# A change to a kernel

A Trainium2 kernel in Tile. Each change is traced through the code before it is run; then its result is given, and at the end why.

## The reference

~~~python
import numpy as np
import jax
import jax.numpy as jnp
def _softmax(x, axis=-1):
    return jax.nn.softmax(x, axis=axis)
def _gelu(x):
    return jax.nn.gelu(x, approximate=True)
def _silu(x):
    return jax.nn.silu(x)
def _sigmoid(x):
    return jax.nn.sigmoid(x)
def _layernorm(x, axis=-1, eps=1e-5):
    m = jnp.mean(x, axis=axis, keepdims=True)
    v = jnp.var(x, axis=axis, keepdims=True)
    return (x - m) / jnp.sqrt(v + eps)
def _scatter_add(tgt, idx, src, axis=0):
    return tgt.at[idx].add(src)
def _segment_sum(src, seg, n):
    return jax.ops.segment_sum(src, seg, n)
kernel_name = 'mk_adj_resnorm_d2_adj_512_ea45e1'
def setup_inputs(seed: int = 0):
    np.random.seed(seed)
    _w = jnp.asarray
    def _rec_inputs():
        import jax
        import jax.numpy as jnp
        _gk = jax.random.key(seed)
        x = -0.0005207 + 1.001 * jax.random.normal(jax.random.fold_in(_gk, 1), (3327, 512), jnp.float32)
        _a = jax.random.bernoulli(jax.random.fold_in(_gk, 2), 0.00120228, (3327, 3327))
        _a = jnp.logical_or(_a, jnp.swapaxes(_a, -1, -2))
        _a = jnp.logical_or(_a, jnp.eye(3327, dtype=bool))
        _af = _a.astype(jnp.float32)
        adj = _af
        return x, adj
    x, adj = _rec_inputs()
    def _L0_gnn_setup():
        import jax, jax.numpy as jnp
        import numpy as np
        N, F, H, FO = (4096, 512, 4, 128)
        NEG_INF = -10000000000.0
        LRELU_ALPHA = 0.2
        key = jax.random.key(seed)
        k_x, k_a, k_w, k_as, k_an = jax.random.split(key, 5)
        X = jax.random.normal(k_x, (N, F), dtype=jnp.float32)
        A = (jax.random.uniform(k_a, (N, N)) < 0.01).astype(jnp.float32)
        A = jnp.minimum(A + jnp.eye(N, dtype=jnp.float32), 1.0)
        W = jax.random.normal(k_w, (H, F, FO), dtype=jnp.float32) * 0.05
        b = jnp.zeros((H, FO), dtype=jnp.float32)
        a_self = jax.random.normal(k_as, (H, FO), dtype=jnp.float32) * 0.05
        a_neigh = jax.random.normal(k_an, (H, FO), dtype=jnp.float32) * 0.05
        return {'X': X, 'A': A, 'W': W, 'b': b, 'a_self': a_self, 'a_neigh': a_neigh}
    _L0_gnn_all = _L0_gnn_setup()
    _L0_gnn_in = {k: v for k, v in _L0_gnn_all.items() if k in ('W', 'b', 'a_self', 'a_neigh', )}
    del _L0_gnn_all
    def _L1_gnn_setup():
        import jax, jax.numpy as jnp
        import numpy as np
        N = 6144
        D_IN = 512
        D_OUT = 512
        DENSITY = 0.005
        key = jax.random.key(seed)
        ks = jax.random.split(key, 12)
        x = jax.random.normal(ks[0], (N, D_IN), dtype=jnp.float32)
        adj_a = (jax.random.uniform(ks[1], (N, N)) < DENSITY).astype(jnp.float32)
        adj_b = (jax.random.uniform(ks[2], (N, N)) < DENSITY).astype(jnp.float32)
        W_sa = jax.random.normal(ks[3], (D_IN, D_OUT), dtype=jnp.float32) * (1.414 / np.sqrt(D_IN + D_OUT))
        a_sa = jax.random.normal(ks[4], (1, 2 * D_OUT), dtype=jnp.float32) * (1.414 / np.sqrt(1 + 2 * D_OUT))
        stdv = 1.0 / np.sqrt(D_OUT)
        W_gcnb = jax.random.uniform(ks[5], (D_IN, D_OUT), minval=-stdv, maxval=stdv, dtype=jnp.float32)
        b_gcnb = jax.random.uniform(ks[6], (D_OUT,), minval=-stdv, maxval=stdv, dtype=jnp.float32)
        s = 1.0 / np.sqrt(2 * D_IN)
        Wa = jax.random.uniform(ks[7], (1, 2 * D_IN), minval=-s, maxval=s, dtype=jnp.float32)
        ba = jax.random.uniform(ks[8], (1,), minval=-s, maxval=s, dtype=jnp.float32)
        Wb = jax.random.uniform(ks[9], (1, 2 * D_IN), minval=-s, maxval=s, dtype=jnp.float32)
        bb = jax.random.uniform(ks[10], (1,), minval=-s, maxval=s, dtype=jnp.float32)
        return {'x': x, 'adj_a': adj_a, 'adj_b': adj_b, 'W_sa': W_sa, 'a_sa': a_sa, 'W_gcnb': W_gcnb, 'b_gcnb': b_gcnb, 'Wa': Wa, 'ba': ba, 'Wb': Wb, 'bb': bb}
    _L1_gnn_all = _L1_gnn_setup()
    _L1_gnn_in = {k: v for k, v in _L1_gnn_all.items() if k in ('W_sa', 'a_sa', 'W_gcnb', 'b_gcnb', 'Wa', 'ba', 'Wb', 'bb', )}
    del _L1_gnn_all
    return {
        "x": x,
        "adj": adj,
        "L0_gnn_W": _L0_gnn_in["W"],
        "L0_gnn_b": _L0_gnn_in["b"],
        "L0_gnn_a_self": _L0_gnn_in["a_self"],
        "L0_gnn_a_neigh": _L0_gnn_in["a_neigh"],
        "L1_gnn_W_sa": _L1_gnn_in["W_sa"],
        "L1_gnn_a_sa": _L1_gnn_in["a_sa"],
        "L1_gnn_W_gcnb": _L1_gnn_in["W_gcnb"],
        "L1_gnn_b_gcnb": _L1_gnn_in["b_gcnb"],
        "L1_gnn_Wa": _L1_gnn_in["Wa"],
        "L1_gnn_ba": _L1_gnn_in["ba"],
        "L1_gnn_Wb": _L1_gnn_in["Wb"],
        "L1_gnn_bb": _L1_gnn_in["bb"],
    }
def reference(x, adj, L0_gnn_W, L0_gnn_b, L0_gnn_a_self, L0_gnn_a_neigh, L1_gnn_W_sa, L1_gnn_a_sa, L1_gnn_W_gcnb, L1_gnn_b_gcnb, L1_gnn_Wa, L1_gnn_ba, L1_gnn_Wb, L1_gnn_bb):
    import jax
    import jax.numpy as jnp
    def _L0_gnn_ref(X, A, W, b, a_self, a_neigh):
        import jax, jax.numpy as jnp
        import numpy as np
        N, F, H, FO = (4096, 512, 4, 128)
        NEG_INF = -10000000000.0
        LRELU_ALPHA = 0.2
        feats = jnp.einsum('nf,hfo->hno', X, W)
        e_s = jnp.einsum('hno,ho->hn', feats, a_self)
        e_n = jnp.einsum('hno,ho->hn', feats, a_neigh)
        logits = e_s[:, :, None] + e_n[:, None, :]
        logits = jnp.where(logits > 0, logits, LRELU_ALPHA * logits)
        logits = logits + NEG_INF * (1.0 - A)[None, :, :]
        attn = jax.nn.softmax(logits, axis=-1)
        out = jnp.einsum('hnm,hmo->hno', attn, feats)
        out = out + b[:, None, :]
        out = jnp.transpose(out, (1, 0, 2)).reshape(X.shape[0], -1)
        return jax.nn.relu(out)
    def _L1_gnn_ref(x, adj_a, adj_b, W_sa, a_sa, W_gcnb, b_gcnb, Wa, ba, Wb, bb):
        import jax, jax.numpy as jnp
        import numpy as np
        N = 6144
        D_IN = 512
        D_OUT = 512
        DENSITY = 0.005
        type_sum_a = adj_a @ x
        type_sum_b = adj_b @ x
        attn_a = jax.nn.sigmoid(jnp.concatenate([type_sum_a, x], axis=1) @ Wa.T + ba)
        attn_b = jax.nn.sigmoid(jnp.concatenate([type_sum_b, x], axis=1) @ Wb.T + bb)
        h = x @ W_sa
        Hd = h.shape[1]
        s_left = h @ a_sa[0, :Hd]
        s_right = h @ a_sa[0, Hd:]
        scores = s_left[:, None] + s_right[None, :]
        e = jnp.where(adj_a != 0, jnp.exp(-jax.nn.leaky_relu(scores, 0.01)), 0.0)
        attn = e / (jnp.sum(e, axis=1, keepdims=True) + 1e-05)
        x_a = attn @ h
        x_b = adj_b @ (x @ W_gcnb) + b_gcnb
        return jax.nn.sigmoid(attn_a * x_a + attn_b * x_b)
    x = _layernorm(x + _L0_gnn_ref(x, adj, L0_gnn_W, L0_gnn_b, L0_gnn_a_self, L0_gnn_a_neigh), axis=-1)
    x = _layernorm(x + _L1_gnn_ref(x, adj, adj, L1_gnn_W_sa, L1_gnn_a_sa, L1_gnn_W_gcnb, L1_gnn_b_gcnb, L1_gnn_Wa, L1_gnn_ba, L1_gnn_Wb, L1_gnn_bb), axis=-1)
    return x
~~~

## The kernel

This version passes the check below. Parts that the changes do not touch are left out, as marked.

~~~python
from contextlib import ExitStack
import concourse.bass as bass
import concourse.tile as tile
from concourse import mybir
from concourse.masks import make_identity
from concourse._compat import with_exitstack
F32 = mybir.dt.float32
AF = mybir.ActivationFunctionType
ALU = mybir.AluOpType
AX = mybir.AxisListType
PSUM = bass.MemoryType.PSUM
P = 128
LN_EPS = 1e-5
I32 = mybir.dt.int32
BF16 = mybir.dt.bfloat16
BIG = 1e30
NEG = 1e10
NG = (12, 14)
S = 24
CAPS = (14, 12, 11, 10, 9, 9, 8, 8, 7, 6, 6, 5) + (14, 13, 11, 10, 10, 9, 9, 8, 8, 7, 7, 6, 5, 4)
STAIRS = (50, 30, 18, 11, 7, 5, 3, 2, 1, 1)
LW = 32
ND = 25
# ... lines 24 to 28 left out
GRP = 4
CH = 512
# ... lines 31 to 77 left out
):
    nc = tc.nc
    N, F = out.shape
    NP = x.shape[0]
    H, FO = a_self.shape
    KT = F // P
    NT = NP // P
    assert len(CAPS) == NT == sum(NG) and NP == N + 1
    HC = F // 2 + H
    ROW = F + 2 * H
    chunks = list(range(0, NP, CH))
    T0 = (0, NG[0])
    B = len(STAIRS)
    C0 = CAPS[0]
    assert sum(STAIRS) == P and C0 == CAPS[NG[0]] and C0 + B == S
    ctx.enter_context(tc.manual_schedule())
    const = ctx.enter_context(tc.tile_pool(name="const", bufs=1))
    dram = ctx.enter_context(tc.tile_pool(name="dram", bufs=1, space=bass.MemoryType.DRAM))
    table0 = dram.tile([NP, ROW], F32, name="table0")
# ... lines 97 to 122 left out
    no_step = const.tile([P, B], F32, name="no_step")
# ... lines 124 to 130 left out
    def row1(j):
        g, i = place(j)
        return x1[g][:, i, :]
    def slots(j):
        return S + 1 if j in T0 else CAPS[j] + 1
    p0 = tc.alloc_tile_pool(name="p0", bufs=1, side="right")
    psl = tc.alloc_tile_pool(name="psl", bufs=1, space=PSUM, side="right")
    pj = tc.alloc_tile_pool(name="pj", bufs=1, side="left")
    psf = tc.alloc_tile_pool(name="psf", bufs=2, space=PSUM, side="left")
    w0 = pj.tile([P, KT, 2, HC], F32, name="w0")
    nc.sync.dma_start(w0, W0)
    a_rows = []
    for s, a in enumerate((a_neigh, a_self)):
        a_row = pj.tile([P, F], F32, name=f"a_row{s}")
# ... lines 145 to 147 left out
    def load_x(i):
        if i < len(chunks):
            cw = min(CH, NP - chunks[i])
            xc = xcs[i] = pj.tile([P, KT, CH], F32, tag="xc", name=f"xc{i}", bufs=3)
            nc.sync.dma_start(xc[:, :, :cw], xB[i] if cw == CH else xL)
    halves = halves_of(NT)
    loaded = {}
    def load_adj(i):
        cw = min(CH, NP - chunks[i])
        for q, (a, b) in enumerate(pairs_of(NT)):
            at = p0.tile([P, 2, CH], F32, tag="at", name=f"at{i}_{a}", bufs=AT)
            nc.sync.dma_start(at[:, :, :cw], adjB[i, q] if cw == CH else adjL[q])
# ... lines 160 to 162 left out
    wsa0 = pj.tile([P, KT, F], F32, name="wsa0")
    nc.scalar.dma_start(wsa0, W_sa.rearrange("(k p) o -> p k o", p=P))
    asa_rows = []
    for s in range(2):
        a_row = pj.tile([P, F], F32, name=f"asa_row{s}")
# ... lines 168 to 175 left out
    pow2 = p0.tile([P, 4, 32], BF16, name="pow2")
    nc.gpsimd.memset(pow2, 0.0)
    pq = p0.tile([P, 8], I32, name="pq")
    nc.gpsimd.iota(pq, pattern=[[-16, 8]], base=0, channel_multiplier=1)
    inside = p0.tile([P, 8], F32, name="inside")
    nc.vector.tensor_scalar(inside, pq, 0, None, ALU.is_ge)
    upto = p0.tile([P, 8], F32, name="upto")
    nc.vector.tensor_scalar(upto, pq, 15, None, ALU.is_le)
    nc.vector.tensor_mul(inside, inside, upto)
    nc.vector.tensor_scalar(inside, inside, 256.0, None, ALU.mult)
# ... lines 186 to 189 left out
    less1 = p0.tile([P, P], BF16, name="less1")
    nc.vector.tensor_scalar(less1, ident, -1.0, None, ALU.mult)
    blk = p0.tile([P, 2], F32, name="blk")
    nc.gpsimd.iota(
        blk, pattern=[[P, 2]], base=0, channel_multiplier=1, allow_small_or_imprecise_dtypes=True
    )
    NM = max(NG)
    degs = p0.tile([P, ND, NM], F32, name="degs")
    nc.gpsimd.iota(
        degs, pattern=[[-1, ND], [0, NM]], base=ND - 1, channel_multiplier=0,
        allow_small_or_imprecise_dtypes=True,
    )
    before = p0.tile([P, P], F32, name="before")
    nc.gpsimd.memset(before, 1.0)
    nc.gpsimd.affine_select(
        before, before, pattern=[[1, P]], compare_op=ALU.is_gt, fill=0.0, base=0, channel_multiplier=-1
    )
    all1 = p0.tile([P, ND * NM], F32, name="all1")
    nc.gpsimd.memset(all1, 1.0)
    st = p0.tile([P, NT, LW], I32, name="st")
    nc.gpsimd.memset(st, 0)
    nc.gpsimd.iota(st[:, :, 0], pattern=[[P, NT]], base=0, channel_multiplier=1)
    for g, n in enumerate(NG):
        nc.gpsimd.iota(st[:, T0[g] : T0[g] + n, S + 1], pattern=[[P, n]], base=0, channel_multiplier=1)
    for s in range(2):
        for hh in range(2):
            prod = pj.tile([P, KT, 2, FO], F32, tag="prod", name=f"prod{s}_{hh}", bufs=4)
            (nc.vector, nc.gpsimd)[s].tensor_mul(
                prod,
                w0[:, :, hh, 0 : 2 * FO].rearrange("p k (h o) -> p k h o", h=2),
                a_rows[s][:, hh * 2 * FO : (hh + 1) * 2 * FO]
                .rearrange("p (k h o) -> p k h o", k=1, h=2)
                .to_broadcast([P, KT, 2, FO]),
            )
            nc.vector.tensor_reduce(w0[:, :, s, 2 * FO + 2 * hh : 2 * FO + 2 * hh + 2], prod, AX.X, ALU.add)
    zrow = pj.tile([1, ROW], F32, name="zrow")
# ... lines 226 to 234 stand in the diff
            for s in range(2):
                src = w[0:1, s * F : (s + 1) * F].rearrange("o (k p) -> p (o k)", p=P)
                nc.gpsimd.dma_start(v1[:, :, 3 * s + 1 + i], src)
    nc.gpsimd.dma_start(bias0, row_bcast(b0, F))
    nc.gpsimd.dma_start(bias_g, row_bcast(b_g, F))
    nc.gpsimd.dma_start(selves, diag)
    nc.gpsimd.memset(bias8, 0.0)
    nc.gpsimd.dma_start(bias8[:, 4:5], row_bcast(ba, 1))
    nc.gpsimd.dma_start(bias8[:, 5:6], row_bcast(bb, 1))
    for s in range(2):
        for k in range(KT):
            prod = pj.tile([P, F], F32, tag="prod1", name=f"sprod{s}_{k}", bufs=2)
# ... lines 247 to 250 left out
    in_step = p0.tile([P, P], F32, name="in_step")
    nc.gpsimd.memset(in_step, 1.0)
    nc.gpsimd.memset(no_step, 0.0)
    for b, n in enumerate(STAIRS):
        o = sum(STAIRS[:b])
        nc.gpsimd.tensor_copy(to_row[:, o : o + n], ident[:, :n])
        nc.gpsimd.affine_select(
            in_step[:, o : o + n], in_step[:, o : o + n], pattern=[[0, n]], compare_op=ALU.is_equal, fill=0.0,
            base=-b, channel_multiplier=1,
        )
        nc.gpsimd.affine_select(
            no_step[:, b : b + 1], no_step[:, b : b + 1], pattern=[[0, 1]], compare_op=ALU.is_ge, fill=-BIG,
            base=n - 1, channel_multiplier=-1,
        )
    deg = [p0.tile([P, n], F32, name=f"deg{i}") for i, n in enumerate(NG)]
    def features(t):
        i = t * P // CH
        xc = xcs[i]
        o = t * P - chunks[i]
        pf = psf.tile([P, 2, 512], F32, tag="pf", name=f"pf{t}")
        for k, hh in ((k, hh) for hh in range(2) for k in range(KT)):
            nc.tensor.matmul(
                pf[:, hh, :HC], xc[:, k, o : o + P], w0[:, k, hh, :], start=(k == 0), stop=(k == KT - 1)
# ... lines 274 to 284 stand in the diff
        t0 = chunks[i] // P
        return (t0, min(CH, NP - chunks[i]) // P, *place(t0))
    def make_codes(i):
        own0, nt = span(i)[:2]
        v = vs[i] = p0.tile([P, 2, CH], F32, tag="v", name=f"v{i}", bufs=2)
        for half, ms in enumerate(halves):
            pc = psl.tile([P, CH], F32, tag=f"pc{half}", name=f"pc{half}_{i}")
# ... lines 292 to 303 left out
            nc.scalar.activation(
                v[:w, half, : nt * P], pc[:w, : nt * P], AF.Identity, bias=blk[:w, half : half + 1]
            )
    def turn_codes(i):
        for j in range(span(i)[1]):
            if j % 2 == 0:
                two = psl.tile([P, 2, 2 * P], F32, tag="pv", name=f"pv{i}_{j}", bufs=2)
# ... lines 311 to 315 left out
    def top_codes(i):
        ent = ents[i] = p0.tile([P, 4, S], F32, tag="ent", name=f"ent{i}", bufs=2)
        for j in range(span(i)[1]):
            top8(nc, p0, ent[:, j, :], pvs[i, j][:, : P + widths[1]], P + widths[1], "v", f"{i}_{j}")
    def decode(i):
        _, nt, _, _ = span(i)
        ent = ents[i]
        bn = p0.tile([P, 4, S], I32, tag="bn", name=f"bn{i}")
        nc.vector.tensor_copy(bn[:, :nt], ent[:, :nt])
        nc.vector.tensor_scalar(bn[:, :nt], bn[:, :nt], 255, None, ALU.bitwise_and)
        code = codes_left[i] = p0.tile([P, 4, S], F32, tag="code", name=f"code{i}")
        nc.vector.tensor_sub(code[:, :nt], ent[:, :nt], bn[:, :nt])
        cand = cands[i] = p0.tile([P, 4, LEVELS, S], F32, tag="cand", name=f"cand{i}")
        bit = p0.tile([P, 4, S], F32, tag="bit", name=f"bit{i}")
        for lv in range(LEVELS):
            nc.vector.tensor_scalar(
                bit[:, :nt].bitcast(I32), code[:, :nt].bitcast(I32), 0x7F800000, None, ALU.bitwise_and
# ... lines 333 to 335 left out
    def pick(i):
# ... lines 337 to 339 left out
        key = p0.tile([P, 4, S], F32, tag="key", name=f"key{i}")
        for j in range(nt):
            top8(nc, p0, key[:, j, :], cands[i][:, j].rearrange("p l s -> p (l s)"), LEVELS * S, "c", t0 + j)
        nc.vector.tensor_scalar(ovf[:, t0 : t0 + nt, 2], key[:, :nt, S - 1], -255.0, None, ALU.add)
        some = p0.tile([P, 4, S], F32, tag="some", name=f"some{i}")
        nc.vector.tensor_scalar(some[:, :nt], key[:, :nt], 255.5, None, ALU.is_gt)
        nc.vector.tensor_reduce(deg[g][:, l0 : l0 + nt], some[:, :nt], AX.X, ALU.add)
        low = p0.tile([P, 4, S], I32, tag="low", name=f"low{i}")
        nc.vector.tensor_copy(low[:, :nt], key[:, :nt])
        nc.vector.tensor_scalar(low[:, :nt], low[:, :nt], 255, 4, ALU.bitwise_and, ALU.logical_shift_left)
        nc.vector.tensor_scalar(
            key[:, :nt].bitcast(I32), key[:, :nt].bitcast(I32), 23, None, ALU.logical_shift_right
        )
        nc.vector.tensor_add(low[:, :nt], low[:, :nt], key[:, :nt].bitcast(I32))
        nc.vector.scalar_tensor_tensor(
            some[:, :nt], low[:, :nt], float(-135 - N), some[:, :nt], ALU.add, ALU.mult
        )
        nc.vector.tensor_scalar(st[:, t0 : t0 + nt, 1 : S + 1], some[:, :nt], float(N), None, ALU.add)
    hot = {}
    def rank_a(g):
        n = NG[g]
        oh = p0.tile([P, ND * NM], F32, tag="oh", name=f"oh{g}")[:, : ND * n]
# ... lines 362 to 366 left out
    def rank_b(g):
# ... lines 368 to 370 left out
        tot = psl.tile([P, CH], F32, tag="pc0", name=f"tot{g}")
        nc.tensor.matmul(tot[:, :w], ones, oh, start=True, stop=True)
        pre = psl.tile([P, CH], F32, tag="pc1", name=f"pre{g}")
        nc.tensor.matmul(pre[:, :w], before, oh, start=True, stop=True)
        tots = p0.tile([P, ND * NM], F32, tag="tots", name=f"tots{g}")[:, :w]
        nc.vector.tensor_copy(tots, tot[:, :w])
        cum = p0.tile([P, ND * NM], F32, tag="cum", name=f"cum{g}")[:, :w]
        nc.vector.tensor_tensor_scan(cum, all1[:, :w], tots, 0.0, ALU.mult, ALU.add)
# ... lines 379 to 381 left out
        rk = p0.tile([P, NM], F32, tag="rk", name=f"rk{g}")
        nc.vector.tensor_reduce(rk[:, :n], cum.rearrange("p (v t) -> p t v", v=ND), AX.X, ALU.add)
        ranki = p0.tile([P, NM], I32, tag="ranki", name=f"ranki{g}", bufs=2)
# ... lines 385 to 397 left out
    def own_x(j):
        nc.gpsimd.indirect_dma_start(
            out=row1(j)[:, 0:F], out_offset=None, in_=x, in_offset=bass.IndirectOffsetOnAxis(ap=own(j), axis=0)
        )
    def covered():
        for g, n in enumerate(NG):
            past = over[:, T0[g] : T0[g] + n, :]
            nc.vector.scalar_tensor_tensor(past, srt[g][:, :, 1 : S + 1], N, past, ALU.is_lt, ALU.mult)
        bad = m0.tile([P, 4], F32, name="bad")
# ... lines 407 to 412 left out
        pb = psx.tile([P, B * H], F32, tag="pcol", name="pbad", bufs=2)
        nc.tensor.matmul(pb[:, 0:1], ones, bad[:, 3:4], start=True, stop=True)
        nc.vector.tensor_copy(flag, pb[0:1, 0:1])
    ts = iter(range(NT))
    def more(n):
        for _ in range(n):
            t = next(ts, None)
            if t is not None:
                features(t)
                later(3)
    def stairs_ready():
        both = psl.tile([P, 2, 2 * P], F32, tag="pv", name="stairs", bufs=2)
# ... lines 425 to 427 left out
        nc.vector.tensor_copy(step_of, both[:, 1, :B])
    def climb(g, pool, psum):
        of = pool.tile([P, B + H], F32, tag="of", name=f"of{g}")
        nc.vector.tensor_copy(of[:, :B], srt[g][:, 0, C0 + 1 : S + 1])
        nc.vector.tensor_copy(of[:, B:], srt[g][:, 0, S + 2 : S + 2 + H].bitcast(F32))
        nc.tensor.matmul(psum, to_row, of, start=True, stop=True)
        nc.vector.tensor_mul(of[:, :B], psum[:, :B], step_of)
        id_ = pool.tile([P, 1], F32, tag="id_", name=f"id_{g}")
        nc.vector.tensor_reduce(id_, of[:, :B], AX.X, ALU.add)
        nc.vector.tensor_copy(ids2[g], id_)
        nc.vector.tensor_copy(es2[g], psum[:, B:])
    NC0 = NG[0] * P // CH
    assert NG[0] * P % CH == 0
# ... lines 441 to 443 left out
    for i in range(len(chunks)):
        make_codes(i)
        more(1)
        if i == NC0:
            rankis[0] = rank_b(0)
            sort(0, rankis[0], nc.gpsimd)
        turn_codes(i)
        top_codes(i)
        decode(i)
# ... lines 453 to 464 stand in the diff
    pj.release()
    gp = ctx.enter_context(tc.tile_pool(name="gp", bufs=1))
    m0 = ctx.enter_context(tc.tile_pool(name="m0", bufs=2))
    ps = ctx.enter_context(tc.tile_pool(name="ps", bufs=1, space=PSUM))
    def gather(table, j):
        g, i = place(j)
        ahead = 0 if table is table1 else 1 + g
        c = CAPS[j] + ahead
# ... lines 473 to 476 left out
        for q0 in range(0, c + more, w):
            m = min(w, c - q0)
            buf = gp.tile([P, U, ROW], F32, tag="g", name=f"g_{nc.next_id()}", bufs=GB)
# ... lines 480 to 504 left out
    def to_nodes(pool, psum, name, cols):
        n = cols.shape[1]
        spread = pool.tile([P, B, n], F32, tag=f"spread{n}", name=f"spread_{name}")
        nc.vector.tensor_tensor(
            spread, step_of.rearrange("p (b o) -> p b o", o=1).to_broadcast([P, B, n]),
            cols.rearrange("p (o n) -> p o n", o=1).to_broadcast([P, B, n]), ALU.mult,
        )
        out = psum[:, : B * n]
        nc.tensor.matmul(out, to_node, spread.rearrange("p b n -> p (b n)"), start=True, stop=True)
        return out.rearrange("p (b n) -> p b n", b=B)
    def to_rows(pool, psum, name, weights):
        n = weights.shape[2]
        out = psum[:, : B * n]
        nc.tensor.matmul(out, to_row, weights.rearrange("p b n -> p (b n)"), start=True, stop=True)
        own_step = pool.tile([P, B, n], F32, tag=f"own_step{n}", name=f"own_step_{name}")
        nc.vector.tensor_tensor(
            own_step, out.rearrange("p (b n) -> p b n", b=B),
            step_of.rearrange("p (b o) -> p b o", o=1).to_broadcast([P, B, n]), ALU.mult,
        )
# ... lines 524 to 560 stand in the diff
    got, ws, accs, ws2 = {}, {}, {}, {}
    def weigh_a(j):
        c = slots(j)
        g, i = place(j)
        w = ws[j] = m0.tile([P, S + 1, H], F32, tag="w", name=f"w{j}", bufs=3)
        es = srt[g][:, i : i + 1, S + 2 : S + 2 + H].bitcast(F32)
        for s0, n, buf, o in got[j]:
            nc.vector.tensor_add(w[:, s0 : s0 + n, :], buf[:, o : o + n, F : F + H], es.to_broadcast([P, n, H]))
        if j in T0:
            logit = m0.tile([P, H], F32, tag="logit", name=f"logit{j}")
            nc.vector.tensor_add(logit, stair[j][:, F : F + H], es2[g])
            small = psx.tile([P, B * H], F32, tag="pcol", name=f"to_nodes{j}", bufs=2)
            nc.vector.tensor_tensor(
                w[:, C0 + 1 :, :], to_nodes(m0, small, f"n{j}", logit),
                no_step.rearrange("p (b o) -> p b o", o=1).to_broadcast([P, B, H]), ALU.add,
            )
        nc.vector.scalar_tensor_tensor(w[:, :c], w[:, :c], 0.2, w[:, :c], ALU.mult, ALU.max)
        mx = m0.tile([P, 1, H], F32, tag="mx", name=f"mx{j}")
# ... lines 579 to 581 left out
    def weigh_b(j):
        c, w = slots(j), ws[j]
        den = m0.tile([P, 1, H], F32, tag="den", name=f"den{j}")
# ... lines 585 to 587 left out
        if j in T0:
            small = psx.tile([P, B * H], F32, tag="pcol", name=f"to_rows{j}", bufs=2)
            ws2[j] = to_rows(m0, small, f"n{j}", w[:, C0 + 1 :, :])
    def attend(j):
        w = ws[j]
        acc = accs[j] = ps.tile([P, F], F32, tag="acc", name=f"acc{j}", bufs=2)
        nc.tensor.matmul(acc, ident, bias0, start=True, stop=False)
        for s0, n, buf, o in got[j]:
            for s in range(s0, s0 + n):
                gv = buf[:, o + s - s0, 0:F].rearrange("p (h o) -> p h o", h=H)
                if s % 3 == 2:
                    for h in range(H):
                        nc.scalar.activation(gv[:, h, :], gv[:, h, :], AF.Copy, scale=w[:, s, h : h + 1])
                else:
                    nc.vector.tensor_tensor(
                        gv, gv, w[:, s, :].rearrange("p (h o) -> p h o", o=1).to_broadcast([P, H, FO]), ALU.mult
                    )
                nc.tensor.matmul(
                    acc, ident, buf[:, o + s - s0, 0:F], start=False, stop=(s == CAPS[j] and j not in T0)
                )
        if j in T0:
            gv = stair[j][:, 0:F].rearrange("p (h o) -> p h o", h=H)
            nc.vector.tensor_tensor(
                gv, gv, ws2[j].rearrange("p (h o) -> p h o", o=1).to_broadcast([P, H, FO]), ALU.mult
            )
            nc.tensor.matmul(acc, to_node, stair[j][:, 0:F], start=False, stop=True)
    turned = {}
    def columns1(j):
# ... lines 616 to 624 stand in the diff
        turned[j] = pcol
    def columns3(j):
        nc.vector.tensor_copy(row1(j)[:, F : F + NCOL], turned[j])
    def publish(j, scale, shift):
        row = row1(j)[:, 0:F]
        nc.scalar.activation(row, row, AF.Identity, scale=scale, bias=shift)
        col = row1(j)[:, F : F + NCOL]
        t = m0.tile([P, NCOL], F32, tag="shifted", name=f"shifted{j}")
        nc.vector.scalar_tensor_tensor(t, v1sum, shift, bias8, ALU.mult, ALU.add)
        nc.vector.scalar_tensor_tensor(col, col, scale, t, ALU.mult, ALU.add)
        scatter("table1", table1[:, :], own(j), row1(j), N - 1)
    AHEAD = 3
    for i in range(AHEAD):
        got[order0[i]] = gather(table0, order0[i])
    sort(1, rankis[1], nc.sync)
    later(len(tasks))
    psl.release()
    p0.release()
    x1b = ctx.enter_context(tc.tile_pool(name="x1b", bufs=1, side="right"))
    x1[1] = x1b.tile([P, NG[1], ROW], F32, name="x1b")
    over = x1b.tile([P, NT, S], F32, name="over")
    psx = tc.alloc_tile_pool(name="psx", bufs=1, space=PSUM, side="right")
    psum = psx.tile([P, B * H], F32, tag="pcol", name="pv1sum", bufs=2)[:, :NCOL]
    for k in range(KT):
        nc.tensor.matmul(psum, ones, v1[:, k, :], start=(k == 0), stop=(k == KT - 1))
    nc.vector.tensor_copy(v1sum, psum)
# ... lines 651 to 680 stand in the diff
            climb(1, m0, psx.tile([P, B * H], F32, tag="pcol", name="climb1", bufs=2)[:, : B + H])
        if i == NG[0]:
            nc.vector.memset(over, 0.0)
            for j, c in enumerate(CAPS):
                if j in T0:
                    nc.vector.tensor_scalar(over[:, j, c:S], no_step, 0.0, None, ALU.is_lt)
                else:
                    nc.vector.memset(over[:, j, c:S], 1.0)
        if i + 1 < NT:
            weigh_a(order0[i + 1])
            weigh_b(order0[i + 1])
# ... lines 692 to 694 left out
    m1 = ctx.enter_context(tc.tile_pool(name="m1", bufs=2))
    ps1 = ctx.enter_context(tc.tile_pool(name="ps1", bufs=1, space=PSUM, side="right"))
# ... lines 697 to 700 left out
    by_len = sorted(range(NT), key=lambda j: CAPS[j])
    order, last, mid = by_len[:6], by_len[6:7], by_len[7:]
    half = len(mid) // 2
    short, long = mid[:half], mid[half:][::-1]
    long = [long[k] for k in (2, 0, 3, 1)] + long[4:]
    while short or long:
        order += long[:1] + short[:1]
        short, long = short[1:], long[1:]
    order += last
    ew, gates, sums, plain, proj, zs, stair_sum = {}, {}, {}, {}, {}, {}, {}
    def weights_a(j):
# ... lines 712 to 725 stand in the diff
        for i, (s0, n, g, _) in enumerate(got[j]):
            nc.vector.tensor_reduce(
                gate[:, 4 + 2 * i : 6 + 2 * i], g[:, :n, F + 1 : F + 3].rearrange("p s i -> p i s"), AX.X, ALU.add
            )
        parts = len(got[j])
        if j in T0:
            nc.vector.tensor_reduce(
                gate[:, 4 + 2 * parts : 6 + 2 * parts], cols[:, :, 1:3].rearrange("p b i -> p i b"), AX.X, ALU.add
            )
            parts += 1
        nc.vector.tensor_add(gate[:, 0:2], gate[:, 4:6], row1(j)[:, F + 4 : F + 6])
        for i in range(1, parts):
            nc.vector.tensor_add(gate[:, 0:2], gate[:, 0:2], gate[:, 4 + 2 * i : 6 + 2 * i])
        nc.scalar.activation(gate[:, 0:2], gate[:, 0:2], AF.Tanh, scale=0.5)
    def weights_b(j):
        c, e, gate = slots(j), ew[j], gates[j]
        nc.vector.tensor_scalar(gate[:, 2:3], gate[:, 2:3], 1e-5, None, ALU.add)
        nc.vector.tensor_scalar(gate[:, 0:2], gate[:, 0:2], 0.5, 0.5, ALU.mult, ALU.add)
        nc.vector.reciprocal(gate[:, 2:3], gate[:, 2:3])
        nc.vector.tensor_scalar(e[:, :c], e[:, :c], gate[:, 2:3], gate[:, 0:1], ALU.mult, ALU.mult)
        if j in T0:
# ... lines 747 to 753 stand in the diff
                if left:
                    got_.add(s0 + i)
                    left -= 1
        return got_
    def scaled_first(j):
        sw = sums[j] = m1.tile([P, F], F32, tag="sw", name=f"sw{j}")
        nc.scalar.activation(sw, row1(j)[:, 0:F], AF.Copy, scale=ew[j][:, 0:1])
        if j in T0:
            scaled = m1.tile([P, F], F32, tag="scaled", name=f"scaled{j}", bufs=1)
            nc.scalar.activation(scaled, stair[j][:, 0:F], AF.Copy, scale=ws2[j])
            stair_sum[j] = ps1.tile([P, F], F32, tag="stair", name=f"stair_sum{j}")
            nc.tensor.matmul(stair_sum[j], to_node, scaled, start=True, stop=True)
    def weighted(j, part):
        e, sw, two = ew[j], sums[j], paired(j)
        cut = max(two) + 2
        for s0, n, g, _ in got[j]:
            for i in range(n):
                s = s0 + i
                if (s < cut) != (part == 0):
                    continue
                nc.vector.scalar_tensor_tensor(sw, g[:, i, 0:F], e[:, s : s + 1], sw, ALU.mult, ALU.add)
# ... lines 775 to 778 left out
    def plain_sum(j, sums_of_two):
        two = paired(j)
        single, double = [(ident, row1(j)[:, 0:F])], []
        for s0, n, g, _ in got[j]:
            for i in range(n):
                if s0 + i - 1 in two:
                    double.append((ident, g[:, i, 0:F]))
                elif s0 + i not in two:
# ... lines 787 to 792 left out
        for i, (to, row) in enumerate(rows):
            nc.tensor.matmul(
                plain[j], to, row, start=(not sums_of_two and i == 0),
                stop=(sums_of_two and i == len(rows) - 1),
            )
    def turn(j, half):
        src = sums[j] if half == 0 else zs[j, "sp"]
        pt = (ps, ps1)[half].tile([P, KT, P], F32, tag="pt", name=f"pt{half}_{j}")
        for k in range(KT):
            nc.tensor.transpose(pt[:, k, :], src[:, k * P : (k + 1) * P], ident)
        sT = zs[j, half] = m1.tile([P, KT, P], F32, tag=f"sT{half}", name=f"sT{half}_{j}")
        nc.scalar.copy(sT, pt)
    def project(j, half):
        sT, wt = zs[j, half], (wsa, wg)[half]
        if half == 0:
            proj[j] = ps1.tile([P, F], F32, tag="po", name=f"po{j}", bufs=2)
# ... lines 809 to 822 stand in the diff
            got[at_(i + 3)] = gather(table1, at_(i + 3))
        if jp is not None:
            sp = zs[jp, "sp"] = m1.tile([P, F], F32, tag="sp", name=f"sp{jp}")
            nc.scalar.activation(sp, plain[jp], AF.Copy, scale=gates[jp][:, 1:2])
            turn(jp, 0)
            turn(jp, 1)
        if j is not None:
            plain_sum(j, False)
            weighted(j, 0)
        if jpp is not None:
# ... lines 833 to 838 stand in the diff
            plain_sum(j, True)
            weighted(j, 1)
        if jp is not None:
            project(jp, 1)
        if j1 is not None:
            weights_a(j1)
        if ready:
            k0, scale, shift = ready
            for k in range(k0, i - 2):
                z = zs[order[k]]
                nc.scalar.activation(
                    z, z, AF.Identity, scale=scale[:, k - k0 : k - k0 + 1], bias=shift[:, k - k0 : k - k0 + 1]
                )
                scatter("out", out, own(order[k]), z, N - 1)
# ... lines 853 to 864 stand in the diff
    tc: tile.TileContext,
    x: bass.AP,
    xT: bass.AP,
    adj: bass.AP,
    adjT: bass.AP,
    W0: bass.AP,
    b0: bass.AP,
# ... lines 872 to 882 left out
):
    nc = tc.nc
    N, F = x.shape
    H, _, FO = W0.shape
    KT = F // P
    NT = (N + P - 1) // P
    NFULL = N // P
    def rows(t):
        return min(P, N - t * P)
    def load_adjT(dst, t0, g, n0, nw):
# ... lines 893 to 897 left out
        else:
            assert g == 1
            load_rows(nc, dst[:, 0, :nw], adjT[t0 * P : N, n0 : n0 + nw], N - t0 * P)
    def groups(g):
        full = [(t, min(g, NFULL - t)) for t in range(0, NFULL, g)]
        return full + ([(NFULL, 1)] if NFULL < NT else [])
    const = ctx.enter_context(tc.tile_pool(name="const", bufs=1))
# ... lines 905 to 909 left out
    nc.vector.memset(eps, LN_EPS)
    nbig = const.tile([P, 1], F32, name="nbig")
    nc.vector.memset(nbig, -BIG)
# ... lines 913 to 919 left out
    ecol = const.tile([P, NT, 2 * H], F32, name="ecol")
    nc.vector.memset(ecol, 0.0)
    en02 = const.tile([P, NT, H], F32, name="en02")
    rcol = const.tile([P, NT, 2, H], F32, name="rcol")
    x1_pool = ctx.enter_context(tc.tile_pool(name="x1", bufs=1))
    x1 = x1_pool.tile([P, NT, F], F32, name="x1")
    def transpose_bcast(dst, col, nr):
        nc.tensor.transpose(dst, col.to_broadcast([nr, P]), ident[:nr, :nr])
    def normalise(pool, t0, tiles, stats):
# ... lines 929 to 933 left out
        for j, t in enumerate(tiles):
            if nr < P:
                nc.scalar.activation(rstd[: rows(t), j : j + 1], stats[: rows(t), j, 1:2], AF.Sqrt, bias=eps[: rows(t)])
        if nr == P:
            nc.scalar.activation(rstd[:, :nt], stats[:, :nt, 1], AF.Sqrt, bias=eps)
        nc.vector.reciprocal(rstd[:, :nt], rstd[:, :nt])
        for j, t in enumerate(tiles):
            r = rows(t)
            nc.vector.tensor_scalar(
                x1[:r, t, :], x1[:r, t, :], stats[:r, j, 0:1], rstd[:r, j : j + 1], ALU.subtract, ALU.mult
            )
    with tc.tile_pool(name="feats", bufs=1) as feats_pool:
        feats = feats_pool.tile([P, NT, F], F32, name="feats")
        with tc.tile_pool(name="p0", bufs=1) as p0, tc.tile_pool(name="p0s", bufs=2) as p0s, tc.tile_pool(
            name="p0ps", bufs=2, space=PSUM
        ) as ps0:
            w0 = p0.tile([P, KT, H, FO], F32, name="w0")
            for h in range(H):
                nc.sync.dma_start(w0[:, :, h, :], W0[h].rearrange("(k p) o -> p k o", p=P))
            v0 = p0.tile([P, KT, 2 * H], F32, name="v0")
            for s, a in enumerate((a_self, a_neigh)):
                a_row = p0s.tile([P, F], F32, tag="a_row", name=f"a_row{s}")
                nc.sync.dma_start(a_row, row_bcast(a, F))
                for k in range(KT):
                    prod = p0s.tile([P, H, FO], F32, tag="prod", name=f"prod{s}_{k}")
# ... lines 959 to 961 left out
            CH = 2 * P
            for c0 in range(0, N, CH):
# ... lines 964 to 966 left out
                for t in range(c0 // P, (c0 + cw + P - 1) // P):
                    r, o = rows(t), t * P - c0
                    pe = ps0.tile([P, 2 * H], F32, tag="pe", name=f"pe{t}")
                    pf = ps0.tile([P, F], F32, tag="pf", name=f"pf{t}")
# ... lines 971 to 985 left out
            MC = (N + NC3 - 1) // NC3
            for t in range(NT):
                r = rows(t)
                for c in range(NC3):
                    m0, mw = c * MC, min(MC, N - c * MC)
# ... lines 991 to 1008 left out
        NB, G = 512, 4
        with tc.tile_pool(name="m0", bufs=2) as m0p, tc.tile_pool(name="m0o", bufs=1, space=PSUM) as pso, tc.tile_pool(
            name="m0t", bufs=2, space=PSUM
        ) as pst:
            for n0 in range(0, N, NB):
                nw = min(NB, N - n0)
                tiles = list(range(n0 // P, (n0 + nw + P - 1) // P))
                rr = m0p.tile([P, 2, H, NB], F32, tag="rr", name=f"rr{n0}")
                for j, t in enumerate(tiles):
                    r = rows(t)
                    for s in range(2):
                        pt = pst.tile([P, H, P], F32, tag="pt", name=f"prr{t}_{s}")
# ... lines 1021 to 1025 left out
                for t0, g in groups(G):
# ... lines 1027 to 1030 left out
                    for t in range(t0, t0 + g):
# ... lines 1032 to 1046 left out
                        first, last = t == 0, t == NT - 1
# ... lines 1048 to 1061 left out
                stats = m0p.tile([P, 4, 2], F32, tag="stats", name=f"stats{n0}")
                for j, t in enumerate(tiles):
# ... lines 1064 to 1066 left out
                    pt = pst.tile([P, H, P], F32, tag="pt", name=f"po_t{t}")
# ... lines 1068 to 1079 left out
                    st6 = m0p.tile([P, 6], F32, tag="st6", name=f"st6_{t}")
# ... lines 1081 to 1091 left out
    with tc.tile_pool(name="p1", bufs=1) as p1, tc.tile_pool(name="p1s", bufs=2) as p1s, tc.tile_pool(
        name="p1ps", bufs=2, space=PSUM
    ) as ps1:
# ... lines 1095 to 1111 left out
        for t in range(NT):
            r = rows(t)
            pt = ps1.tile([P, KT, P], F32, tag="pt", name=f"x1t{t}")
            for k in range(KT):
                nc.tensor.transpose(pt[:, k, :r], x1[:r, t, k * P : (k + 1) * P], ident[:r, :r])
            xt1 = p1s.tile([P, KT, P], F32, tag="xt1", name=f"xt1_{t}")
# ... lines 1118 to 1121 left out
            for k in range(KT):
                first, last = k == 0, k == KT - 1
# ... lines 1124 to 1134 left out
    NB = NJ * P
    with tc.tile_pool(name="m1", bufs=2) as m1p, tc.tile_pool(name="m1o", bufs=1, space=PSUM) as pso, tc.tile_pool(
        name="m1t", bufs=2, space=PSUM
    ) as pst:
        for n0 in range(0, N, NB):
# ... lines 1140 to 1142 left out
            for j, t in enumerate(tiles):
                r = rows(t)
                pt = pst.tile([P, 2, P], F32, tag="pt", name=f"psr{t}")
# ... lines 1146 to 1152 left out
            for t0, g in groups(G):
                at = m1p.tile([P, G, NB], F32, tag="at", name=f"at{n0}_{t0}")
                load_adjT(at, t0, g, n0, nw)
                for t in range(t0, t0 + g):
# ... lines 1157 to 1166 left out
                    first, last = t == 0, t == NT - 1
# ... lines 1168 to 1178 left out
            stats = m1p.tile([P, 4, 2], F32, tag="stats", name=f"stats1_{n0}")
            for j, t in enumerate(tiles):
                r = rows(t)
                pd = pst.tile([P, 3], F32, tag="pt", name=f"pd1_{t}")
# ... lines 1183 to 1194 left out
                za = m1p.tile([P, F], F32, tag="za", name=f"za{t}")
# ... lines 1196 to 1202 left out
                st6 = m1p.tile([P, 6], F32, tag="st6", name=f"st6b_{t}")
# ... lines 1204 to 1209 left out
def gat_then_gated_gnn(tc, x, xT, xB, xL, adj, adjT, adjB, adjL, diag, xo, W0, W0B, b0, a_self, a_neigh, *rest):
    N = adj.shape[0]
    with tc.tile_pool(name="flag", bufs=1) as pool:
# ... lines 1213 to 1216 left out
def laid_out(x, adj, W0):
    import numpy as np
    F = x.shape[1]
    pad = -x.shape[0] % P
    xp = np.pad(x, [(0, pad), (0, 0)])
    NP = xp.shape[0]
    full = NP // CH * CH
# ... lines 1224 to 1226 left out
    H, _, FO = W0.shape
# ... lines 1228 to 1255 left out
def kernel(**inputs):
# ... lines 1257 to 1262 left out
    arrays, args = {}, {}
    for name, a in laid.items():
        a = np.ascontiguousarray(a)
        arrays[f"in_{name}"] = a
        args[name] = nc.dram_tensor(f"in_{name}", a.shape, mybir.dt.from_np(a.dtype), kind="ExternalInput").ap()
# ... lines 1268 to 1272 left out
~~~

## The check

Each version is built for the chip and then run in the instruction-level simulator with its race detector on. The run must end, and the outputs must be finite and agree with the reference within bounds. A version can fail by a data race, a semaphore race, a deadlock, NaN or inf, wrong values, a read of memory that it has not written, or a refusal by the build. The simulator fills memory that was never written with NaN and refuses most reads of bytes that still belong to an earlier tile. Tile gives a tile its slot at its first write; tiles of one tag take their slots in the order in which the code first writes them, while other ready work may be reordered; a deadlock over slots is found when the kernel is built.

## Change 1, to the kernel above

~~~diff
--- before.py
+++ after.py
@@ -226,9 +226,11 @@
     nc.gpsimd.memset(zrow, 0.0)
     nc.gpsimd.memset(zrow[:, F : F + 1], BIG)
     nc.gpsimd.dma_start(table1[N:NP, :], zrow)
-    nrow = pj.tile([1, ROW], F32, name="nrow")
-    nc.gpsimd.memset(nrow, 0.0)
-    nc.gpsimd.memset(nrow[:, F : F + H], -BIG)
+    pad = p0.tile([P, 1], F32, name="pad")
+    nc.gpsimd.memset(pad, 0.0)
+    nc.gpsimd.affine_select(
+        pad, pad, pattern=[[0, 1]], compare_op=ALU.is_ge, fill=-BIG, base=P - 2, channel_multiplier=-1
+    )
     nc.gpsimd.memset(v1, 0.0)
     with nc.allow_non_contiguous_dma(reason="four vectors of 512, onto partitions"):
         for i, w in enumerate((Wa, Wb)):
@@ -274,11 +276,12 @@
             )
         row = pj.tile([P, ROW], F32, tag="row", name=f"row{t}", bufs=4)
         nc.scalar.copy(row[:, 0:F].rearrange("p (h o) -> p h o", h=2), pf[:, :, 0 : F // 2])
-        nc.scalar.copy(row[:, F:ROW].rearrange("p (h o) -> p h o", h=2), pf[:, :, F // 2 : HC])
+        nc.scalar.activation(
+            row[:, F:ROW].rearrange("p (h o) -> p h o", h=2), pf[:, :, F // 2 : HC], AF.Identity,
+            bias=pad if t == NT - 1 else 0.0,
+        )
         nc.scalar.copy(st[:, t, S + 2 : S + 2 + H].bitcast(F32), pf[:, 1, F // 2 : HC])
         nc.gpsimd.dma_start(table0[t * P : (t + 1) * P, :], row)
-        if t == NT - 1:
-            nc.gpsimd.dma_start(table0[N:NP, F : F + H], nrow[:, F : F + H])
     widths = [32 * ((len(ms) + 3) // 4) for ms in halves]
     vs, pvs, ents, cands, codes_left = {}, {}, {}, {}, {}
     def span(i):
@@ -453,12 +456,11 @@
         pick(i)
         if i == NC0 - 1:
             rank_a(0)
-        if i == NC0 + 1:
-            climb(0, p0, psl.tile([P, CH], F32, tag="pc1", name="climb0")[:, : B + H])
         more(4)
     later(len(tasks))
     nc.sync.dma_start(own1[:, 0, :], xo)
     nc.sync.dma_start(own1[:, 1, :], table0[NG[0] * P : NP, :])
+    climb(0, p0, psl.tile([P, CH], F32, tag="pc1", name="climb0")[:, : B + H])
     rank_a(1)
     rankis[1] = rank_b(1)
     psf.release()
@@ -524,37 +526,36 @@
         w2 = pool.tile([P, n], F32, tag=f"w2_{n}", name=f"w2_{name}")
         nc.vector.tensor_reduce(w2, own_step.rearrange("p b n -> p n b"), AX.X, ALU.add)
         return w2
-    def stats(pool, y, mv):
-        st6 = pool.tile([P, 6], F32, tag="st6", name=f"st6_{nc.next_id()}")
-        nc.vector.bn_stats(st6, y)
-        nc.vector.bn_aggr(mv, st6)
-    def rsqrt(pool, mv, n, tag):
-        v = pool.tile([P, GRP], F32, tag="rv", name=f"rv{tag}")[:, :n]
-        r = pool.tile([P, GRP], F32, tag="rr", name=f"rr{tag}")[:, :n]
-        t = pool.tile([P, GRP], F32, tag="rt", name=f"rt{tag}")[:, :n]
-        d = pool.tile([P, GRP], F32, tag="rd", name=f"rd{tag}")[:, :n]
-        nc.vector.tensor_scalar(v, mv[:, :n, 1], LN_EPS, None, ALU.add)
-        nc.vector.tensor_scalar(t.bitcast(I32), v.bitcast(I32), 1, None, ALU.logical_shift_right)
-        nc.vector.tensor_scalar(r.bitcast(I32), t.bitcast(I32), -1.0, float(0x5F3759DF), ALU.mult, ALU.add)
-        for _ in range(3):
-            nc.vector.tensor_mul(t, r, r)
-            nc.vector.scalar_tensor_tensor(t, t, -0.5, v, ALU.mult, ALU.mult)
-            nc.vector.scalar_tensor_tensor(r, t, 1.5, r, ALU.add, ALU.mult)
-        nc.vector.scalar_tensor_tensor(d, mv[:, :n, 0], -1.0, r, ALU.mult, ALU.mult)
-        return r, d
     class Norm:
         def __init__(self, pool, tag, ends):
             self.pool, self.tag, self.ends = pool, tag, ends
-            self.first, self.mv = 0, None
+            self.first, self.of = 0, None
+        def total(self, k):
+            if self.of is None:
+                self.of = self.pool.tile([P, 2, GRP], F32, tag="of", name=f"of{self.tag}{k}")
+            i = k - self.first
+            return self.of[:, 0, i : i + 1]
         def add(self, k, y):
-            if self.mv is None:
-                self.mv = self.pool.tile([P, GRP, 2], F32, tag="mv", name=f"mv{self.tag}{k}")
-            stats(self.pool, y, self.mv[:, k - self.first, :])
-            if k not in self.ends:
-                return None
+            i = k - self.first
+            less_mean = self.of[:, 0, i : i + 1]
+            nc.vector.tensor_scalar(less_mean, less_mean, -1.0 / F, None, ALU.mult)
+            square = self.pool.tile([P, F], BF16, tag="square", name=f"square{self.tag}{k}", bufs=1)
+            nc.scalar.activation(square, y, AF.Square, bias=less_mean, accum_out=self.of[:, 1, i : i + 1])
+            return k in self.ends
+        def finish(self, k):
             n = k - self.first + 1
-            done = (self.first, *rsqrt(self.pool, self.mv, n, f"{self.tag}{k}"))
-            self.first, self.mv = k + 1, None
+            tile_ = lambda t: self.pool.tile([P, GRP], F32, tag=t, name=f"{t}{self.tag}{k}")[:, :n]
+            v, r, t, d = (tile_(x) for x in ("rv", "rr", "rt", "rd"))
+            nc.vector.tensor_scalar(v, self.of[:, 1, :n], 1.0 / F, LN_EPS, ALU.mult, ALU.add)
+            nc.vector.tensor_scalar(t.bitcast(I32), v.bitcast(I32), 1, None, ALU.logical_shift_right)
+            nc.vector.tensor_scalar(r.bitcast(I32), t.bitcast(I32), -1.0, float(0x5F3759DF), ALU.mult, ALU.add)
+            for _ in range(3):
+                nc.vector.tensor_mul(t, r, r)
+                nc.vector.scalar_tensor_tensor(t, t, -0.5, v, ALU.mult, ALU.mult)
+                nc.vector.scalar_tensor_tensor(r, t, 1.5, r, ALU.add, ALU.mult)
+            nc.vector.tensor_mul(d, self.of[:, 0, :n], r)
+            done = (self.first, r, d)
+            self.first, self.of = k + 1, None
             return done
     first = list(range(NG[0]))
     order0 = first[-2:][::-1] + first[:-2] + list(range(NG[0], NT))
@@ -616,9 +617,11 @@
         pt = turned[j] = psx.tile([P, KT, P], F32, tag="pt", name=f"x1t{j}", bufs=2)
         for k in range(KT):
             nc.tensor.transpose(pt[:, k, :], row1(j)[:, k * P : (k + 1) * P], ident)
+        xt1s[j] = m0.tile([P, KT, P], F32, tag="xt1", name=f"xt1_{j}")
+        nc.scalar.copy(xt1s[j], pt)
+    xt1s = {}
     def columns2(j):
-        xt1 = m0.tile([P, KT, P], F32, tag="xt1", name=f"xt1_{j}")
-        nc.scalar.copy(xt1, turned[j])
+        xt1 = xt1s[j]
         pcol = psx.tile([P, B * H], F32, tag="pcol", name=f"pcol{j}", bufs=2)[:, :NCOL]
         for k in range(KT):
             nc.tensor.matmul(pcol, xt1[:, k, :], v1[:, k, :], start=(k == 0), stop=(k == KT - 1))
@@ -651,30 +654,31 @@
     norm = Norm(m0, "n0", {3, 7, 11, 15, 19, 22, 23, 24, 25})
     weigh_a(order0[0])
     weigh_b(order0[0])
-    ready = [[], []]
+    ready, full = [], False
     for i in range(NT + 3):
         if i + AHEAD < NT:
             j = order0[i + AHEAD]
             got[j] = gather(table0, j)
-        for args in ready[0]:
+        for args in ready:
             publish(*args)
-        ready = [ready[1], []]
+        ready = []
+        if i < NT:
+            attend(order0[i])
         if 2 <= i < NT + 2:
             columns2(order0[i - 2])
-        if i < NT:
-            attend(order0[i])
+        if full:
+            k0, scale, shift = norm.finish(i - 2)
+            ready = [
+                (order0[k], scale[:, k - k0 : k - k0 + 1], shift[:, k - k0 : k - k0 + 1]) for k in range(k0, i - 1)
+            ]
+        full = False
         if 0 < i <= NT:
             j = order0[i - 1]
             y = row1(j)[:, 0:F]
             xj = y if j < NG[0] else got[j][0][2][:, 0, 0:F]
-            nc.vector.scalar_tensor_tensor(y, accs[j], 0.0, xj, ALU.max, ALU.add)
+            nc.vector.scalar_tensor_tensor(y, accs[j], 0.0, xj, ALU.max, ALU.add, accum_out=norm.total(i - 1))
             columns1(j)
-            done = norm.add(i - 1, y)
-            if done:
-                k0, scale, shift = done
-                ready[1] = [
-                    (order0[k], scale[:, k - k0 : k - k0 + 1], shift[:, k - k0 : k - k0 + 1]) for k in range(k0, i)
-                ]
+            full = norm.add(i - 1, y)
         if 2 <= i < NT + 2:
             columns3(order0[i - 2])
         if i == 5:
@@ -712,14 +716,15 @@
         c = slots(j)
         e = ew[j] = m1.tile([P, S + 1], F32, tag="e", name=f"e{j}", bufs=3)
         gate = gates[j] = m1.tile([P, 12], F32, tag="gate", name=f"gate{j}", bufs=5)
+        s_left = row1(j)[:, F + 3 : F + 4]
         nc.scalar.copy(e[:, 0:1], row1(j)[:, F + 6 : F + 7])
         for s0, n, g, _ in got[j]:
-            nc.vector.tensor_scalar(e[:, s0 : s0 + n], g[:, :n, F], row1(j)[:, F + 3 : F + 4], None, ALU.add)
+            nc.scalar.activation(e[:, s0 : s0 + n], g[:, :n, F], AF.Identity, bias=s_left)
         if j in T0:
             small = ps1.tile([P, B * H], F32, tag="small", name=f"to_nodes1_{j}")
             cols = to_nodes(m1, small, f"l1_{j}", stair[j][:, F : F + 3])
             nc.vector.scalar_tensor_tensor(
-                e[:, C0 + 1 :], cols[:, :, 0], row1(j)[:, F + 3 : F + 4], no_step, ALU.add, ALU.subtract
+                e[:, C0 + 1 :], cols[:, :, 0], s_left, no_step, ALU.add, ALU.subtract
             )
         nc.vector.scalar_tensor_tensor(e[:, :c], e[:, :c], 0.01, e[:, :c], ALU.mult, ALU.max)
         nc.scalar.activation(e[:, :c], e[:, :c], AF.Exp, scale=-1.0, accum_out=gate[:, 2:3])
@@ -747,7 +752,7 @@
             small = ps1.tile([P, B * H], F32, tag="small", name=f"to_rows1_{j}")
             ws2[j] = to_rows(m1, small, f"l1_{j}", e[:, C0 + 1 :].rearrange("p (b o) -> p b o", o=1))
     def paired(j):
-        left = 4 + (CAPS[j] >= 13)
+        left = 4 + (CAPS[j] >= 13) if j not in order[-4:] else 1
         got_ = set()
         for s0, n, g, _ in got[j]:
             for i in range(0, n - 1, 2):
@@ -809,14 +814,14 @@
         for k in range(KT):
             nc.tensor.matmul(proj[j], sT[:, k, :], wt[:, k, :], start=(half + k == 0), stop=(half + k == KT))
     ends = {3, 7, 11, 15, 19, 22, 24, 25}
-    norm = Norm(m1, "n1", ends)
+    norm = Norm(m0, "n1", ends)
     at_ = lambda i: order[i] if 0 <= i < NT else None
     for i in range(3):
         got[at_(i)] = gather(table1, at_(i))
     weights_a(at_(0))
     weights_b(at_(0))
     scaled_first(at_(0))
-    ready = None
+    ready, full = None, False
     for i in range(NT + 3):
         j, j1, jp, jpp = at_(i), at_(i + 1), at_(i - 1), at_(i - 2)
         if at_(i + 3) is not None:
@@ -833,6 +838,8 @@
             za = zs[jpp] = m1.tile([P, F], F32, tag="za", name=f"za{jpp}", bufs=GRP + 3)
             nc.vector.scalar_tensor_tensor(za, bias_g, gates[jpp][:, 1:2], proj[jpp], ALU.mult, ALU.add)
             nc.scalar.activation(za, za, AF.Tanh, scale=0.5)
+        if full:
+            ready = norm.finish(i - 3)
         if jp is not None:
             project(jp, 0)
         if j is not None:
@@ -853,12 +860,13 @@
             ready = None
         if jpp is not None:
             za = zs[jpp]
-            nc.vector.scalar_tensor_tensor(za, za, 0.5, row1(jpp)[:, 0:F], ALU.mult, ALU.add)
+            nc.vector.scalar_tensor_tensor(
+                za, za, 0.5, row1(jpp)[:, 0:F], ALU.mult, ALU.add, accum_out=norm.total(i - 2)
+            )
         if j1 is not None:
             weights_b(j1)
             scaled_first(j1)
-        if jpp is not None:
-            ready = norm.add(i - 2, zs[jpp])
+        full = jpp is not None and norm.add(i - 2, zs[jpp])
 @with_exitstack
 def dense_pass(
     ctx: ExitStack,
~~~

### Trace

1. Hunks in order.
 - (a) `nrow` (pj) goes; `pad` [P,1] (p0) arrives, filled by GpSimd.
 - (b) The logit columns of `row` come from an Identity activation with `bias=pad` on the last tile, and the patch DMA to `table0[N:NP, F:F+H]` goes.
 - (c) `climb(0, ...)` (psl tag `pc1`, p0 tag `of`) moves from trip `NC0 + 1` to after the chunk loop.
 - (d) `stats` and `rsqrt` go. `Norm` now has `total`, `add` and `finish`, with m0 tags `of`, `square`, `rv`, `rr`, `rt`, `rd`.
 - (e) The copy of `pt` to `xt1` moves into `columns1`, through dictionary `xt1s`.
 - (f) The first layer's loop has `attend` before `columns2`, a deferred `finish`, and `accum_out`.
 - (g) `weights_a` adds `s_left` on ScalarE.
 - (h) `paired` gives 1 for the last four of `order`.
 - (i) The second layer's `Norm` uses m0, with a deferred `finish` and `accum_out`.

2. Pad values. `base=P - 2, channel_multiplier=-1` gives 126-p. Partitions 0..126 keep 0; 127 gets -BIG. N=3327, NP=3328, and tile 25 covers rows 3200..3327, so partition 127 of the last tile is row N. Its features and products come from the padding of x, which `np.pad` makes zero, so the logits become 0-1e30. The old patch changed only F:F+H; now F+H:ROW of that row is -1e30 too. Does anything read those columns of `table0`? `weigh_a` reads only `F : F + H` of the gathered rows, and the self logits come from `st[:, t, S + 2 ...]`, still a plain copy of `pf`. `plain` and `columns` never use the old F+H columns in a printed line. Row N itself has all its slots at -1e30, equal after the leaky step, as under the old patch.

3. Order of `pad` and legality. `pad` is written by GpSimd before `features` is called by `more`. A [P,1] F32 bias from SBUF with a PSUM input is a legal ScalarE form. The row DMA now covers all 520 columns of row N, so nothing in `table0` is left unwritten, and `own1[:, 1, :]` reads after that DMA through Tile's tracked dependency. One write fewer to row N removes an ordering rather than needing one.

4. Does anything need `ids2[0]` or `es2[0]` before the moved `climb`? The printed readers are `weigh_a` (`es2[g]`) and whatever in `gather` fetches `stair[j]`; the first gathers are issued at `for i in range(AHEAD)`, with order0[0..2] = 11, 10, 0, all after the climb. The queued tasks' bodies are left out, so they cannot be inspected. `srt[0]` is complete by then, since `later(len(tasks))` precedes it. In psl, `pc1` has one slot: climb0's tile takes it after the last `pc1` of `make_codes`, is read by two vector ops inside `climb`, and `pre1` follows in code order. p0 and psl are both still open.

5. `Norm` by hand, first layer. At i=1, `total(0)` creates `of` and the vector op writes the sum into column 0; `add(0)` turns it into -mean, and ScalarE sums (y-mean)² into `of[:, 1, 0]`. At i=4, k=3 is an end, so `full` is true. At i=5, `finish(3)` has n=4 and v = sum/512+eps; d = (-mean)*r, which equals the old d. It then sets first=4 and `of=None`, before `total(4)` in that same trip. Columns beyond n are never read, so no unwritten bytes enter.

6. `publish` timing. `finish(3)` fills `ready` at i=5 with k 0..3, and it is published at i=6. `columns3(order0[3])` is at i=5, so the columns exist. Last: k=25 at i=26, `finish(25)` at i=27, publish at i=28, the last trip of `range(NT + 3)`. Near the end, finishes come at 24, 25, 26, 27 and each publish comes one trip later, ahead of the next `finish`; two slots of `rr` and `rd` suffice.

7. Tag `of` in m0 is now shared with `climb(1, m0, ...)`. Can the slots lock up? The condition of that call is left out, but `climb`'s tile lives only inside the call. At most one `Norm` tile is live then, because `finish` of the old group precedes the first write of the new one. That is two live tiles in two slots of max(56, 32) bytes. Slots free by earlier code in every case, so no cycle arises here.

8. `square` has one slot, is written only by ScalarE and never read. It is BF16, but `accum_out` is F32, and the Trainium skill states that the accumulator adds fp32 results, so BF16 rounding does not reach the variance. Whether the builder objects to a BF16 main output is not shown; the accumulating operand itself is full precision. On VectorE, a sum results from `scalar_tensor_tensor` with `accum_out` in both uses. The read of `less_mean` right after it on the same engine is a hazard that the Trainium skill says needs a semaphore; Tile sees both accesses on `of` and emits it. The ScalarE bias read crosses engines and is tracked the same way.

9. `xt1s` is assigned before any call of `columns1`. `xt1` for order0[i-1] is written at trip i and read by `columns2` at trip i+1, before the next `columns1`; two slots hold. `attend` before `columns2` only changes PE order: acc of trip i has two slots, and the previous one is read by VectorE in the same trip without needing any later PE work. `pcol` from `columns2` is drained by `columns3` in the trip.

10. `weights_a`: the input `g[:, :n, F]` is [P,n] and strided, the bias is [P,1] F32; both in SBUF. Pad entries 1e30 stay finite, leaky keeps 1e30, and Exp with scale -1 gives 0. The T0 columns still come from VectorE into `e[:, C0 + 1 :]`, and both precede the leaky op.

11. `paired` with 1 is `(4 + ...) if ... else 1`. For a first chunk of two or more rows starting at s0=1, two={1} and cut=3. `weighted` part 0 covers s=1,2, where the pair is formed in left-out lines; `plain_sum(j, True)` still has one double row, which carries `stop`. `max(two)` would fail only with every chunk one row long; chunk width is left out, but the old code already needed pairs for the same tiles.

12. Second layer: `add(k)` at i=k+2, `finish(i - 3)` at i=k+3, and the output loop `range(k0, i - 2)` ends at k in that same trip. Last: k=25, i=28, inside the loop. `za` has 7 slots; up to four of a group plus the following one stay live. A `finish` precedes the next `total(i - 2)`. The dropped constant 0.5 of the sigmoid cancels in the mean, as it did with `bn_stats`.

13. Space. m0 gains about 1 KiB (`square`) and two small `of` slots, less `st6` and `mv`; m1 loses its statistics tags; pj loses `nrow`. The total cannot be formed from printed lines.

14. Weighing: values, slot order and trips all agree. The riskiest new access is the accumulator column of `of` crossing VectorE to ScalarE to `finish`; it is closed by `finish` running before `total` renews `of`. What remains is a build objection over space or the BF16 `square`, which no printed line supports. The forecast is that the version passes.

Verdict before the run: it passes the check (chance of passing: 80 in 100).

### Result

The version passed the check. It also gave the right result on a Trainium2 chip.

## Why change 1 passed

A near version produced NaN or inf:

~~~text
NonfiniteError: table1_67 has 1040 nan elements, 1.5625% of the runs that the gather moves
~~~

From that version to this one:

~~~diff
--- before.py
+++ after.py
@@ -655,12 +655,12 @@
     weigh_a(order0[0])
     weigh_b(order0[0])
-    ready, full = [[], []], False
+    ready, full = [], False
     for i in range(NT + 3):
         if i + AHEAD < NT:
             j = order0[i + AHEAD]
             got[j] = gather(table0, j)
-        for args in ready[0]:
+        for args in ready:
             publish(*args)
-        ready = [ready[1], []]
+        ready = []
         if i < NT:
             attend(order0[i])
@@ -669,5 +669,5 @@
         if full:
             k0, scale, shift = norm.finish(i - 2)
-            ready[1] = [
+            ready = [
                 (order0[k], scale[:, k - k0 : k - k0 + 1], shift[:, k - k0 : k - k0 + 1]) for k in range(k0, i - 1)
             ]
~~~

The easiest break is the end of the first layer's loop. Trips are `range(NT + 3)`, 0 to 28 with NT = 26. The old code filled `ready[1]` in the trip of the last `add`, i = 26, and the two-stage list published it at 28. Now `full = norm.add(i - 1, y)` only sets a flag, and `norm.finish(i - 2)` runs one trip later, at 27. A single stage, `ready = [` with `for args in ready:` in the next trip, brings the last `publish` to 28, the final trip.

The near version kept `ready = [ready[1], []]` as well. Its group for k = 25 enters `ready[1]` at 27, moves to `ready[0]` at 28 after that trip's publish loop, and would be published at 29, which does not exist. Tile `order0[25]` = 25 therefore never reaches `table1`, apart from row N, which `zrow` writes.

The message fits: 1040 elements are two rows of ROW = 520, and 1.5625% is 2 of 128 gathered rows. That these two rows belong to tile 25 is likely; the message names no row. The rule, that a delay of one more trip needs one stage fewer under the same trip count, comes from the code; the message confirms the NaN.

The trace in hindsight. Step 6 decided it: `finish(25)` at 27 and publish at 28, "the last trip of `range(NT + 3)`", which recounts correctly. Step 14 ranked the accumulator column as riskiest instead of that edge.

Step 13 is false in "two small `of` slots": `climb(1, m0, ...)` already gave m0 the tag `of` at 14 floats, 56 bytes, and the Norm tile needs 32, so that tag grows by 0 bytes.

Step 7 is false in "The condition of that call is left out": the hunk that starts at line 651 ends with line 680, `if i == 5:`, and the `climb(1, m0, ...)` call is the next printed line. Its conclusion holds, since `finish(3)` precedes both `total(4)` and that call in trip 5.

Step 8's doubt over the BF16 `square` and step 13's over space are settled by the build. Steps 4, 11 and 13 rested partly on left-out lines: the queued tasks, the chunk width, and the space total.

To carry over. When a loop's deferred work is split so that its producer runs one trip later, recount the trip in which the last group leaves the queue against the loop's final trip, and check that a queue stage was removed to match.
